# Retention scan state: full-size `state` buffer replaced by in-place products in a deeper `zz` ring with a small `carry` tile, and deeper `vg`/`uu` rings

A Trainium2 kernel in raw Bass, reviewed for correctness before it was run.

## The reference

~~~python
import numpy as np
import jax
import jax.numpy as jnp
def _softmax(x, axis=-1):
    return jax.nn.softmax(x, axis=axis)
def _gelu(x):
    return jax.nn.gelu(x, approximate=True)
def _silu(x):
    return jax.nn.silu(x)
def _sigmoid(x):
    return jax.nn.sigmoid(x)
def _layernorm(x, axis=-1, eps=1e-05):
    m = jnp.mean(x, axis=axis, keepdims=True)
    v = jnp.var(x, axis=axis, keepdims=True)
    return (x - m) / jnp.sqrt(v + eps)
def _scatter_add(tgt, idx, src, axis=0):
    return tgt.at[idx].add(src)
def _segment_sum(src, seg, n):
    return jax.ops.segment_sum(src, seg, n)
kernel_name = 'mk_lm_tower_d1_tok_ids1024_r4_026ec1'
def setup_inputs(seed: int=0):
    np.random.seed(seed)
    _w = jnp.asarray
    def _rec_inputs():
        import jax
        import jax.numpy as jnp
        _rk = jax.random.key(seed)
        x = jax.random.randint(jax.random.fold_in(_rk, 1), (2, 1024), 0, 12564, jnp.int32)
        return x
    x = _rec_inputs()
    def _L0_tok_setup():
        import jax, jax.numpy as jnp
        import numpy as np
        VOCAB, DIM, N_DOM, EXP = (50257, 256, 8, 32)
        B, S = (4, 1024)
        key = jax.random.key(seed)
        k1, k2, k3, k4, k5, k6 = jax.random.split(key, 6)
        token_ids = jax.random.randint(k1, (B, S), 0, VOCAB, dtype=jnp.int32)
        dom = jax.random.randint(k2, (VOCAB,), 0, N_DOM, dtype=jnp.int32)
        routed = jax.random.uniform(k3, (VOCAB,)) < 0.2
        domain_map = jnp.where(routed, dom, jnp.int32(-1))
        emb_table = jax.random.normal(k4, (VOCAB, DIM), dtype=jnp.float32) * 0.02
        lim_e = 0.1 * np.sqrt(6.0 / (DIM + EXP))
        lim_p = 0.1 * np.sqrt(6.0 / (EXP + DIM))
        W_exp = jax.random.uniform(k5, (N_DOM, EXP, DIM), minval=-lim_e, maxval=lim_e, dtype=jnp.float32)
        W_proj = jax.random.uniform(k6, (N_DOM, DIM, EXP), minval=-lim_p, maxval=lim_p, dtype=jnp.float32)
        return {'token_ids': token_ids, 'domain_map': domain_map, 'emb_table': emb_table, 'W_exp': W_exp, 'W_proj': W_proj}
    _L0_tok_all = _L0_tok_setup()
    _L0_tok_in = {k: v for k, v in _L0_tok_all.items() if k in ('domain_map', 'emb_table', 'W_exp', 'W_proj')}
    del _L0_tok_all
    def _L0_attn_setup():
        import jax, jax.numpy as jnp
        import numpy as np
        import math
        B, L, D, H = (4, 1024, 256, 16)
        d = D // H
        def _stp_forward(x, Wqkv_w, Wqkv_b, out_w, out_b, W_static, Lambda_raw, Gamma):
            b, l, dm = x.shape
            scale = 1.0 / math.sqrt(d)
            qkv = x @ Wqkv_w.T + Wqkv_b
            qkv = qkv.reshape(b, l, 3, H, d)
            qkv = jnp.transpose(qkv, (2, 0, 3, 1, 4))
            q, k, v = (qkv[0], qkv[1], qkv[2])
            k = k * scale
            retention = 1.0 - jax.nn.sigmoid(Lambda_raw)
            qs = jnp.moveaxis(q, 2, 0)
            ks_ = jnp.moveaxis(k, 2, 0)
            vs = jnp.moveaxis(v, 2, 0)
            def step(state, qkv_t):
                q_t, k_t, v_t = qkv_t
                hebbian = jnp.einsum('bhi,bhj->bhij', v_t, k_t)
                state = retention[None] * state + Gamma[None] * hebbian
                y_t = jnp.einsum('bhij,bhj->bhi', W_static[None] + state, q_t)
                return (state, y_t)
            state0 = jnp.zeros((b, H, d, d), dtype=x.dtype)
            _, ys = jax.lax.scan(step, state0, (qs, ks_, vs))
            y = jnp.transpose(ys, (1, 0, 2, 3)).reshape(b, l, dm)
            return y @ out_w.T + out_b
        key = jax.random.key(seed)
        ks = jax.random.split(key, 8)
        s = 0.02
        x = jax.random.normal(ks[0], (B, L, D), dtype=jnp.float32)
        Wqkv_w = jax.random.normal(ks[1], (3 * D, D), dtype=jnp.float32) * s
        Wqkv_b = jnp.zeros((3 * D,), dtype=jnp.float32)
        out_w = jax.random.normal(ks[2], (D, D), dtype=jnp.float32) * s
        out_b = jnp.zeros((D,), dtype=jnp.float32)
        W_static = jax.random.normal(ks[3], (H, d, d), dtype=jnp.float32) * s
        Lambda_raw = jax.random.uniform(ks[4], (H, d, d), dtype=jnp.float32, minval=-3.0, maxval=3.0)
        g = 0.5 / math.sqrt(d)
        Gamma = jax.random.uniform(ks[5], (H, d, d), dtype=jnp.float32, minval=-g, maxval=g)
        return {'x': x, 'Wqkv_w': Wqkv_w, 'Wqkv_b': Wqkv_b, 'out_w': out_w, 'out_b': out_b, 'W_static': W_static, 'Lambda_raw': Lambda_raw, 'Gamma': Gamma}
    _L0_attn_all = _L0_attn_setup()
    _L0_attn_in = {k: v for k, v in _L0_attn_all.items() if k in ('Wqkv_w', 'Wqkv_b', 'out_w', 'out_b', 'W_static', 'Lambda_raw', 'Gamma')}
    del _L0_attn_all
    def _L0_ffn_setup():
        import jax, jax.numpy as jnp
        import numpy as np
        QMAX = 127.0
        EPS = 1e-08
        def _quantize_per_token(x):
            amax = jnp.clip(jnp.max(jnp.abs(x), axis=-1, keepdims=True), EPS, None)
            scale = amax / QMAX
            x_q = jnp.clip(jnp.round(x / scale), -128, 127)
            return (x_q, scale)
        def _quantize_per_channel(w):
            amax = jnp.clip(jnp.max(jnp.abs(w), axis=-1, keepdims=True), EPS, None)
            scale = amax / QMAX
            w_q = jnp.clip(jnp.round(w / scale), -128, 127)
            return (w_q, scale)
        key = jax.random.key(seed)
        k1, k2, k3 = jax.random.split(key, 3)
        B, S, DIN, DOUT = (8, 1024, 256, 256)
        x = jax.random.normal(k1, (B, S, DIN), dtype=jnp.float32)
        weight = jax.random.normal(k2, (DOUT, DIN), dtype=jnp.float32) * 0.02
        bias = jax.random.normal(k3, (DOUT,), dtype=jnp.float32)
        return {'x': x, 'weight': weight, 'bias': bias}
    _L0_ffn_all = _L0_ffn_setup()
    _L0_ffn_in = {k: v for k, v in _L0_ffn_all.items() if k in ('weight', 'bias')}
    del _L0_ffn_all
    return {'x': x, 'L0_tok_domain_map': _L0_tok_in['domain_map'], 'L0_tok_emb_table': _L0_tok_in['emb_table'], 'L0_tok_W_exp': _L0_tok_in['W_exp'], 'L0_tok_W_proj': _L0_tok_in['W_proj'], 'L0_attn_Wqkv_w': _L0_attn_in['Wqkv_w'], 'L0_attn_Wqkv_b': _L0_attn_in['Wqkv_b'], 'L0_attn_out_w': _L0_attn_in['out_w'], 'L0_attn_out_b': _L0_attn_in['out_b'], 'L0_attn_W_static': _L0_attn_in['W_static'], 'L0_attn_Lambda_raw': _L0_attn_in['Lambda_raw'], 'L0_attn_Gamma': _L0_attn_in['Gamma'], 'L0_ffn_weight': _L0_ffn_in['weight'], 'L0_ffn_bias': _L0_ffn_in['bias']}
def reference(x, L0_tok_domain_map, L0_tok_emb_table, L0_tok_W_exp, L0_tok_W_proj, L0_attn_Wqkv_w, L0_attn_Wqkv_b, L0_attn_out_w, L0_attn_out_b, L0_attn_W_static, L0_attn_Lambda_raw, L0_attn_Gamma, L0_ffn_weight, L0_ffn_bias):
    import jax
    import jax.numpy as jnp
    def _L0_tok_ref(token_ids, domain_map, emb_table, W_exp, W_proj):
        import jax, jax.numpy as jnp
        import numpy as np
        VOCAB, DIM, N_DOM, EXP = (50257, 256, 8, 32)
        B, S = (4, 1024)
        base = emb_table[token_ids]
        dom = domain_map[token_ids]
        out = base
        n_domains = W_exp.shape[0]
        for d in range(n_domains):
            mask = (dom == d)[..., None].astype(base.dtype)
            expanded = jnp.einsum('bsd,ed->bse', base, W_exp[d])
            corr = jnp.einsum('bse,de->bsd', expanded, W_proj[d])
            out = out + 0.1 * corr * mask
        return out
    def _L0_attn_ref(x, Wqkv_w, Wqkv_b, out_w, out_b, W_static, Lambda_raw, Gamma):
        import jax, jax.numpy as jnp
        import numpy as np
        import math
        B, L, D, H = (4, 1024, 256, 16)
        d = D // H
        def _stp_forward(x, Wqkv_w, Wqkv_b, out_w, out_b, W_static, Lambda_raw, Gamma):
            b, l, dm = x.shape
            scale = 1.0 / math.sqrt(d)
            qkv = x @ Wqkv_w.T + Wqkv_b
            qkv = qkv.reshape(b, l, 3, H, d)
            qkv = jnp.transpose(qkv, (2, 0, 3, 1, 4))
            q, k, v = (qkv[0], qkv[1], qkv[2])
            k = k * scale
            retention = 1.0 - jax.nn.sigmoid(Lambda_raw)
            qs = jnp.moveaxis(q, 2, 0)
            ks_ = jnp.moveaxis(k, 2, 0)
            vs = jnp.moveaxis(v, 2, 0)
            def step(state, qkv_t):
                q_t, k_t, v_t = qkv_t
                hebbian = jnp.einsum('bhi,bhj->bhij', v_t, k_t)
                state = retention[None] * state + Gamma[None] * hebbian
                y_t = jnp.einsum('bhij,bhj->bhi', W_static[None] + state, q_t)
                return (state, y_t)
            state0 = jnp.zeros((b, H, d, d), dtype=x.dtype)
            _, ys = jax.lax.scan(step, state0, (qs, ks_, vs))
            y = jnp.transpose(ys, (1, 0, 2, 3)).reshape(b, l, dm)
            return y @ out_w.T + out_b
        return _stp_forward(x, Wqkv_w, Wqkv_b, out_w, out_b, W_static, Lambda_raw, Gamma)
    def _L0_ffn_ref(x, weight, bias):
        import jax, jax.numpy as jnp
        import numpy as np
        QMAX = 127.0
        EPS = 1e-08
        def _quantize_per_token(x):
            amax = jnp.clip(jnp.max(jnp.abs(x), axis=-1, keepdims=True), EPS, None)
            scale = amax / QMAX
            x_q = jnp.clip(jnp.round(x / scale), -128, 127)
            return (x_q, scale)
        def _quantize_per_channel(w):
            amax = jnp.clip(jnp.max(jnp.abs(w), axis=-1, keepdims=True), EPS, None)
            scale = amax / QMAX
            w_q = jnp.clip(jnp.round(w / scale), -128, 127)
            return (w_q, scale)
        B, S, DIN = x.shape
        w_q, w_scale = _quantize_per_channel(weight.astype(jnp.float32))
        x_flat = x.reshape(-1, DIN).astype(jnp.float32)
        x_q, x_scale = _quantize_per_token(x_flat)
        out = jnp.matmul(x_q, w_q.T) * x_scale * w_scale.T
        out = out.reshape(B, S, -1) + bias
        return out.astype(x.dtype)
    h = _L0_tok_ref(x, L0_tok_domain_map, L0_tok_emb_table, L0_tok_W_exp, L0_tok_W_proj)
    h = h + _L0_attn_ref(_layernorm(h, axis=-1), L0_attn_Wqkv_w, L0_attn_Wqkv_b, L0_attn_out_w, L0_attn_out_b, L0_attn_W_static, L0_attn_Lambda_raw, L0_attn_Gamma)
    h = h + _L0_ffn_ref(_layernorm(h, axis=-1), L0_ffn_weight, L0_ffn_bias)
    return h
_drawn_inputs = setup_inputs
def setup_inputs(seed=0):
    import zlib
    import numpy as np
    out = dict(_drawn_inputs(seed))
    spreads = {'L0_attn_Wqkv_b': (0.0, 0.8), 'L0_attn_out_b': (0.0, 2.0)}
    factors = {'L0_tok_W_exp': 56.125,
     'L0_tok_W_proj': 57.013,
     'L0_attn_Lambda_raw': 8.0,
     'L0_attn_Gamma': 8.0,
     'L0_attn_W_static': 64.0,
     'L0_ffn_weight': 5.826}
    for name, (base, spread) in spreads.items():
        noise = np.random.default_rng([zlib.crc32(name.encode()), seed]).standard_normal(out[name].shape)
        drawn = base * np.exp(spread * noise) if base else spread * noise
        out[name] = jnp.asarray(drawn.astype(out[name].dtype))
    for name, factor in factors.items():
        out[name] = (out[name] * factor).astype(out[name].dtype)
    return out
~~~

## The kernel before

This version passed the check below.

~~~python
from contextlib import ExitStack
import numpy as np
import concourse.bass as bass
from concourse import mybir
from concourse.alu_op_type import AluOpType as ALU
F32 = mybir.dt.float32
BF16 = mybir.dt.bfloat16
I32 = mybir.dt.int32
ACT = mybir.ActivationFunctionType
AX = mybir.AxisListType
P = 128
BATCH, SEQ, DIM, HEADS, HD = 2, 1024, 256, 16, 16
TOKENS = BATCH * SEQ
NTILE = TOKENS // P
T = 512
TT = T // P
NC = TOKENS // T
KD = DIM // P
HG = HEADS * HD // P
UNITS = HG * HD
NB = 4
NA = HD // NB
PARTS = 3
NDOM, EXP = 8, 32
ROUND = 12582912.0
QMAX, QEPS, LNEPS = 127.0, 1e-8, 1e-5
LAG = 8
LEAD = 4
NVR, NVG, NU, NZ = 2, 4, 4, 8
FRONT, BACK, OWN = 1, -1, 0
PE_PLAN = [(0, OWN, "q", 1), (5, BACK, "attn", 0), (5.5, BACK, "attn", 1), (7, FRONT, "base_t", 0),
           (7.5, FRONT, "base_t", 1), (8.5, FRONT, "expand", 0), (9.2, FRONT, "expand", 1), (10, BACK, "xq_t", 0),
           (10.5, BACK, "xq_t", 1), (12, BACK, "ffn", 0), (12.5, BACK, "ffn", 1), (13, FRONT, "masked_t", 0),
           (13.5, FRONT, "masked_t", 1), (14.5, FRONT, "corr", 0), (15.2, FRONT, "corr", 1), (18, FRONT, "xhat_t", 0),
           (18.5, FRONT, "xhat_t", 1), (19.5, FRONT, "v", 0), (20.1, FRONT, "v", 1), (21, FRONT, "v_less", 0), (21.2, FRONT, "v_less", 1), (22, FRONT, "v_less2", 0),
           (22.2, FRONT, "v_less2", 1), (22.5, FRONT, "k", 0), (23.5, FRONT, "k", 1), (24.5, FRONT, "q", 0)]
ACT_PLAN = [(1, OWN, "q", 1), (4, BACK, "y", 1), (5.5, BACK, "attn", 0), (6, BACK, "attn", 1), (6.4, BACK, "sqrt2", 0), (6.8, BACK, "sqrt2", 1), (7.3, BACK, "xhat2", 0), (7.7, BACK, "xhat2", 1),
            (7.5, FRONT, "base_t", 0), (8, FRONT, "base_t", 1), (9, BACK, "quant", 0), (9.4, BACK, "quant", 1), (10.5, BACK, "xq_t", 0),
            (11, BACK, "xq_t", 1), (13.8, FRONT, "masked_t", 0), (14.2, FRONT, "masked_t", 1),
            (15, FRONT, "corr", 0), (15.6, FRONT, "corr", 1), (16.4, FRONT, "sqrt1", 0), (16.8, FRONT, "sqrt1", 1), (17.3, FRONT, "xhat", 0), (17.7, FRONT, "xhat", 1), (18.5, FRONT, "xhat_t", 0),
            (19, FRONT, "xhat_t", 1), (20, OWN, "y", 0), (20.4, FRONT, "v_hi", 0), (21, FRONT, "v_hi", 1),
            (21.5, FRONT, "v_mid", 0), (22, FRONT, "v_mid", 1), (22.5, FRONT, "v_lo", 0), (23, FRONT, "v_lo", 1), (23.2, FRONT, "k", 0), (24.4, FRONT, "k", 1),
            (25.5, FRONT, "q", 0)]
DVE_PLAN = [(6, BACK, "stat2", 0), (6.3, BACK, "stat2", 1), (7, BACK, "rstd2", 0), (7.4, BACK, "rstd2", 1), (8, BACK, "amax", 0), (8.4, BACK, "amax", 1),
            (9.3, FRONT, "mask", 0), (9.8, FRONT, "mask", 1), (13, BACK, "out", 0), (13.4, BACK, "out", 1),
            (15.2, FRONT, "stat1", 0), (16, FRONT, "stat1", 1), (17, FRONT, "rstd1", 0), (17.4, FRONT, "rstd1", 1)]
POOL_PLAN = [(-30, FRONT, "gather", 0), (-29, FRONT, "gather", 1), (-28, FRONT, "gather", 2), (-27, FRONT, "gather", 3), (-25, FRONT, "domain", 0), (-24, FRONT, "domain", 1), (-23, FRONT, "domain", 2), (-22, FRONT, "domain", 3), (9, BACK, "bias", 0)]
PE_SETUP = [(5, "w_t", 0), (5.5, "w_t", 1)]
ACT_SETUP = [(10, "bo_hi", 0), (12, "bo_mid", 0), (14, "bo_lo", 0), (4, "w_round", 0), (6, "w_hi", 0), (9, "w_mid", 0)]
DVE_SETUP = [(11, "bo_less", 0), (13, "bo_less2", 0), (3, "w_amax", 0), (5, "w_deq", 0), (7, "w_res", 0), (10, "w_lo", 0)]
def calendar(plan, setup, lead):
    at = {}
    for phase in range(-1, NC + 1):
        for tau, kind, name, half in plan:
            c = phase + kind
            if 0 <= c < NC:
                when = tau + phase * UNITS + lead
                at.setdefault(int(when // 1), []).append((when, name, c, half))
    for tau, name, half in setup:
        at.setdefault(int(tau + lead), []).append((tau + lead, name, 0, half))
    return {slot: [entry[1:] for entry in sorted(todo)] for slot, todo in at.items()}
def tower_kernel(nc, ids, domain_map, table, w_exp, w_proj, w_q, w_k, w_v, b_q, b_k, b_v, w_o, b_o,
                 static, lam, gam, w_f, b_f, dom_of_col, ident, first_rows, sel_v, sel_y, out):
    pe_at = calendar(PE_PLAN, PE_SETUP, LEAD)
    act_at = calendar(ACT_PLAN, ACT_SETUP, LEAD)
    dve_at = calendar(DVE_PLAN, DVE_SETUP, 0)
    pool_at = calendar(POOL_PLAN, [], 0)
    SLOTS = range(-3 * UNITS, (NC + 1) * UNITS)
    uses = [key for slot in SLOTS for key in pe_at.get(slot, []) if not key[0].startswith("v_less")]
    use = {key: (n % 2, n // 2) for n, key in enumerate(uses)}
    def unit(g):
        c, n = divmod(g, UNITS)
        hg, m = divmod(n, HD)
        return c, n, hg, m % NA, m // NA
    with ExitStack() as ctx:
        def sb(name, shape, dt=F32):
            return ctx.enter_context(nc.sbuf_tensor(name, shape, dt))
        def ps(name, shape, dt=F32):
            return ctx.enter_context(nc.psum_tensor(name, shape, dt))
        def sem(name):
            return ctx.enter_context(nc.semaphore(name))
        ids_sb = sb("ids_sb", [P, NTILE], I32)
        wexp = sb("wexp", [P, KD, NDOM * EXP])
        wproj = sb("wproj", [P, KD, DIM])
        wq = sb("wq", [P, KD, DIM])
        wk = sb("wk", [P, KD, DIM])
        wv = sb("wv", [P, KD, DIM])
        wo = sb("wo", [P, HG, DIM])
        wf = sb("wf", [P, KD, DIM])
        wf_parts = sb("wf_parts", [P, PARTS, KD, DIM], BF16)
        bq = sb("bq", [P, HG])
        bk = sb("bk", [P, HG])
        bk4 = sb("bk4", [P, HG])
        bv = sb("bv", [P, HG])
        bo = sb("bo", [P, DIM])
        bf = sb("bf", [P, DIM])
        wst = sb("wst", [P, HG, P])
        lam_sb = sb("lam_sb", [P, UNITS])
        gam_sb = sb("gam_sb", [P, UNITS])
        domcol = sb("domcol", [P, NDOM * EXP])
        idf = sb("idf", [P, P])
        idb = sb("idb", [P, P], BF16)
        rows32 = sb("rows32", [PARTS * 32, P])
        rows = sb("rows", [PARTS * 32, P], BF16)
        bo_part = sb("bo_part", [P, PARTS - 1, DIM], BF16)
        bo_rows = sb("bo_rows", [PARTS * 32, DIM], BF16)
        neg_idb = sb("neg_idb", [P, P], BF16)
        selv32 = sb("selv32", [P, NB, P])
        selv = sb("selv", [P, NB, P], BF16)
        sely = sb("sely", [P, NB, 32])
        rnd = sb("rnd", [P, 1])
        rnd_neg = sb("rnd_neg", [P, 1])
        dom_i = sb("dom_i", [P, NTILE], I32)
        dom_f = sb("dom_f", [P, NTILE])
        tok = sb("tok", [P, NTILE, DIM])
        emb_t = sb("emb_t", [P, KD, T])
        act_t = sb("act_t", [P, KD, T])
        masked = sb("masked", [P, TT, DIM])
        tmp_f = sb("tmp_f", [P, TT, DIM])
        tmp_b = sb("tmp_b", [P, TT, DIM])
        xq = sb("xq", [P, TT, DIM], BF16)
        xq_t = sb("xq_t", [P, KD, T], BF16)
        kk = sb("kk", [P, 2, HG, T])
        q_sb = sb("q_sb", [P, HG, T])
        v_part = [sb(f"v_part{p}", [P, HG, T], BF16) for p in range(PARTS)]
        v_rows = sb("v_rows", [PARTS * 32, 2, HG, NA, T], BF16)
        y_t = sb("y_t", [P, HG, T])
        vg = sb("vg", [P, NVG, T])
        uu = sb("uu", [P, NU, T])
        state = sb("state", [P, UNITS, T])
        zz = sb("zz", [P, NZ, T])
        bn = sb("bn", [P, 2, TT, 6])
        mv = sb("mv", [P, 2, TT, 2])
        ve = sb("ve", [P, 2, TT])
        sd = sb("sd", [P, 2, TT])
        nr = sb("nr", [P, 2, 4, TT])
        rstd = sb("rstd", [P, 2, TT])
        nmr = sb("nmr", [P, 2, TT])
        am = sb("am", [P, TT])
        xs = sb("xs", [P, TT])
        xinv = sb("xinv", [P, TT])
        wam = sb("wam", [P, KD])
        ws = sb("ws", [P, KD])
        winv = sb("winv", [P, KD])
        vr_ps = ps("vr_ps", [P, NVR, T])
        q_ps = ps("q_ps", [P, HG, T])
        y_ps = ps("y_ps", [P, T])
        scr = ps("scr", [P, 2, T])
        r_ps = ps("r_ps", [P, T])
        scr_two = [scr[:, i, :].rearrange("p (b d) -> p b d", b=2) for i in range(2)]
        scr_bf = [scr[:, i, 0:T // 2].bitcast(BF16).rearrange("p (k t) -> p k t", k=KD) for i in range(2)]
        s_ids = sem("s_ids")
        s_w_tok, s_w_tok2, s_w_qkv, s_w_unit, s_w_back = (sem(n) for n in ("s_w_tok", "s_w_tok2", "s_w_qkv", "s_w_unit", "s_w_back"))
        s_base = [[sem(f"s_base{c}_{h}") for h in range(2)] for c in range(NC)]
        s_dom = [sem(f"s_dom{c}") for c in range(NC)]
        s_const = sem("s_const")
        s_cast = sem("s_cast")
        s_sig = sem("s_sig")
        s_ret = sem("s_ret")
        s_full = [sem("s_full0"), sem("s_full1")]
        s_free = [sem("s_free0"), sem("s_free1")]
        s_var = [sem("s_var1"), sem("s_var2")]
        s_sqrt = [sem("s_sqrt1"), sem("s_sqrt2")]
        s_rstd = [sem("s_rstd1"), sem("s_rstd2")]
        s_xhat = [sem("s_xhat1"), sem("s_xhat2")]
        s_vleft = [sem("s_vleft0"), sem("s_vleft1")]
        s_vpart = [sem("s_vhi"), sem("s_vmid")]
        s_vrows = [sem(f"s_vrows{p}") for p in range(PARTS)]
        s_amax = sem("s_amax")
        s_round = sem("s_round")
        s_xq = sem("s_xq")
        s_h2b = sem("s_h2b")
        s_stored = sem("s_stored")
        s_vr = sem("s_vr")
        s_vg = sem("s_vg")
        s_u = sem("s_u")
        s_scan = sem("s_scan")
        s_z = sem("s_z")
        s_y = sem("s_y")
        s_yt = sem("s_yt")
        s_bo = sem("s_bo")
        s_wq = sem("s_wq")
        s_dve = sem("s_dve")
        def filled(eng, name, c, h):
            bank, before = use[name, c, h]
            eng.wait_ge(s_full[bank], before + 1)
            return bank
        def taken(eng, name, c, h):
            bank, before = use[name, c, h]
            eng.wait_ge(s_free[bank], before + 1)
        block = ctx.enter_context(nc.Block())
        @block.sync
        def _(sp):
            sp.dma_start(ids_sb[:], ids).then_inc(s_ids, 16)
            for dst, src in ((idf, ident), (wexp, w_exp), (domcol, dom_of_col)):
                sp.dma_start(dst[:], src).then_inc(s_w_tok, 16)
            sp.dma_start(wproj[:], w_proj).then_inc(s_w_tok2, 16)
            for dst, src in ((wv, w_v), (bv, b_v), (wk, w_k), (bk, b_k), (wq, w_q), (bq, b_q)):
                sp.dma_start(dst[:], src).then_inc(s_w_qkv, 16)
            for dst, src in ((lam_sb, lam), (gam_sb, gam), (wst, static), (selv32, sel_v), (sely, sel_y)):
                sp.dma_start(dst[:], src).then_inc(s_w_unit, 16)
            for dst, src in ((wf, w_f), (wo, w_o), (bo, b_o), (rows32, first_rows), (bf, b_f)):
                sp.dma_start(dst[:], src).then_inc(s_w_back, 16)
            out_v = out.rearrange("b (c t p) d -> (b c) p t d", c=2 * SEQ // T, p=P)
            def move_v(c):
                if c >= 2:
                    sp.wait_ge(s_vr, UNITS * (c - 1))
                for p in range(PARTS):
                    if p < PARTS - 1:
                        sp.wait_ge(s_vpart[p], HG * (c + 1))
                    else:
                        taken(sp, "v", c, 0)
                        taken(sp, "v", c, 1)
                    for a in range(NA):
                        sp.dma_start(v_rows[32 * p:32 * p + 32, c % 2, :, a, :],
                                     v_part[p][32 * a:32 * a + 32, :, :]).then_inc(s_vrows[p], 16)
            def store(c):
                for h in range(2):
                    taken(sp, "ffn", c, h)
                    sp.dma_start(out_v[2 * c + h], tok[:, TT * c + 2 * h:TT * c + 2 * h + 2, :]).then_inc(s_stored, 16)
            move_v(0)
            for c in range(1, NC):
                if c >= 2:
                    store(c - 2)
                move_v(c)
            store(NC - 2)
            store(NC - 1)
            sp.wait_ge(s_stored, 16 * 2 * NC)
        @block.gpsimd
        def _(pool):
            pool.wait_ge(s_ids, 16)
            def gather(c, t):
                ix = bass.IndirectOffsetOnAxis(ap=ids_sb[:, TT * c + t:TT * c + t + 1], axis=0)
                pool.indirect_dma_start(tok[:, TT * c + t, :], None, table, ix).then_inc(s_base[c][t // 2], 16)
            def domain(c, t):
                ix = bass.IndirectOffsetOnAxis(ap=ids_sb[:, TT * c + t:TT * c + t + 1], axis=0)
                pool.indirect_dma_start(dom_i[:, TT * c + t:TT * c + t + 1], None, domain_map, ix)\
                    .then_inc(s_dom[c], 16)
            def bias(c, _):
                pool.wait_ge(s_xhat[1], 2 * c + 2)
                if c == 0:
                    pool.wait_ge(s_w_back, 80)
                h = tok[:, TT * c:TT * c + TT, :]
                pool.tensor_tensor(h, h, bf[:].rearrange("p (o d) -> p o d", o=1).to_broadcast([P, TT, DIM]),
                                   ALU.add).then_inc(s_h2b, 1)
            stage = {"gather": gather, "domain": domain, "bias": bias}
            for slot in SLOTS:
                if 0 <= slot < NC * UNITS:
                    c, n, hg, a, b = unit(slot)
                    if n == 0:
                        taken(pool, "k", c, 0)
                        taken(pool, "k", c, 1)
                    pool.wait_ge(s_vg, slot + 1)
                    if slot >= NU:
                        pool.wait_ge(s_scan, slot - NU + 1)
                    pool.tensor_tensor(uu[:, slot % NU, :], vg[:, slot % NVG, :], kk[:, c % 2, hg, :],
                                       ALU.mult).then_inc(s_u, 1)
                for name, c, h in pool_at.get(slot, []):
                    stage[name](c, h)
        @block.scalar
        def _(act):
            act.wait_ge(s_w_tok, 48)
            act.activation(idb[:], idf[:], ACT.Copy).then_inc(s_cast, 1)
            act.wait_ge(s_w_unit, 80)
            act.activation(lam_sb[:], lam_sb[:], ACT.Sigmoid).then_inc(s_sig, 1)
            act.activation(selv[:], selv32[:], ACT.Copy)
            act.activation(neg_idb[:], idf[:], ACT.Copy, scale=-1.0).then_inc(s_cast, 1)
            act.wait_ge(s_w_tok2, 16)
            act.activation(wproj[:], wproj[:], ACT.Copy, scale=0.1).then_inc(s_cast, 1)
            act.wait_ge(s_w_qkv, 96)
            act.activation(bk4[:], bk[:], ACT.Copy, scale=0.25).then_inc(s_cast, 1)
            act.wait_ge(s_cast, 4)
            def evacuate(name, dst, reader):
                def step(c, h):
                    bank = filled(act, name, c, h)
                    if c >= 1 and reader:
                        filled(act, reader[0], c - 1, h if reader[1] is None else reader[1])
                    act.activation(dst[:, :, T // 2 * h:T // 2 * (h + 1)], scr_two[bank], ACT.Copy)\
                       .then_inc(s_free[bank], 1)
                return step
            def residual(name):
                def step(c, h):
                    bank = filled(act, name, c, h)
                    act.activation(tok[:, TT * c + 2 * h:TT * c + 2 * h + 2, :], scr_two[bank], ACT.Copy)\
                       .then_inc(s_free[bank], 1)
                return step
            def q(c, hg):
                bank = filled(act, "q", c, hg)
                if c >= 1:
                    act.wait_ge(s_y, (UNITS * (c - 1) + HD * (hg + 1)) // NA)
                act.activation(q_sb[:, hg, :], scr[:, bank, :], ACT.Identity, bias=bq[:, hg:hg + 1])
                act.activation(q_ps[:, hg, :], scr[:, bank, :], ACT.Identity, bias=bq[:, hg:hg + 1])\
                   .then_inc(s_free[bank], 1)
            def v_part_of(p):
                def step(c, hg):
                    bank = filled(act, "v", c, hg)
                    if p:
                        act.wait_ge(s_vleft[p - 1], HG * c + hg + 1)
                    if c >= 1 and hg == 0:
                        act.wait_ge(s_vrows[p], 16 * NA * c)
                        if c == 1:
                            act.wait_ge(s_vr, HD)
                    act.activation(v_part[p][:, hg, :], scr[:, bank, :], ACT.Identity, bias=bv[:, hg:hg + 1])\
                       .then_inc(s_free[bank] if p == PARTS - 1 else s_vpart[p], 1)
                return step
            def k(c, hg):
                bank = filled(act, "k", c, hg)
                if c >= 2:
                    act.wait_ge(s_u, UNITS * (c - 1))
                act.activation(kk[:, c % 2, hg, :], scr[:, bank, :], ACT.Identity, bias=bk4[:, hg:hg + 1],
                               scale=HD ** -0.5).then_inc(s_free[bank], 1)
            def y(c, hg):
                act.wait_ge(s_y, (UNITS * c + HD * (hg + 1)) // NA)
                if c >= 1:
                    filled(act, "attn", c - 1, 1)
                act.activation(y_t[:, hg, :], y_ps[:], ACT.Copy).then_inc(s_yt, 1)
            def sqrt(n):
                def step(c, h):
                    act.wait_ge(s_var[n], 2 * c + h + 1)
                    two = slice(2 * h, 2 * h + 2)
                    act.activation(sd[:, n, two], ve[:, n, two], ACT.Sqrt).then_inc(s_sqrt[n], 1)
                return step
            def xhat(n, dst):
                def step(c, h):
                    if n == 0 and c >= 1:
                        filled(act, "xhat_t", c - 1, h)
                    act.wait_ge(s_rstd[n], 2 * c + h + 1)
                    for t in (2 * h, 2 * h + 1):
                        last = act.activation(dst[:, t, :], tok[:, TT * c + t, :], ACT.Identity,
                                              bias=nmr[:, n, t:t + 1], scale=rstd[:, n, t:t + 1])
                    last.then_inc(s_xhat[n], 1)
                return step
            def quant(c, h):
                act.wait_ge(s_amax, 2 * c + h + 1)
                for t in (2 * h, 2 * h + 1):
                    last = act.activation(tmp_b[:, t, :], tmp_b[:, t, :], ACT.Identity, bias=rnd[:],
                                          scale=xinv[:, t:t + 1])
                last.then_inc(s_round, 1)
                act.wait_ge(s_round, 2 * c + h + 1)
                if c >= 1:
                    filled(act, "xq_t", c - 1, h)
                two = slice(2 * h, 2 * h + 2)
                act.activation(xq[:, two, :], tmp_b[:, two, :], ACT.Identity, bias=rnd_neg[:]).then_inc(s_xq, 1)
            def xq_evac(c, h):
                bank = filled(act, "xq_t", c, h)
                if c >= 1:
                    filled(act, "ffn", c - 1, h)
                act.activation(xq_t[:, :, T // 2 * h:T // 2 * (h + 1)], scr_bf[bank], ACT.Copy)\
                   .then_inc(s_free[bank], 1)
            def bo_hi(*_):
                act.wait_ge(s_w_back, 80)
                act.activation(rows[:], rows32[:], ACT.Copy)
                act.activation(bo_part[:, 0, :], bo[:], ACT.Copy).then_inc(s_bo, 1)
            def bo_mid(*_):
                act.wait_ge(s_bo, 2)
                act.activation(bo_rows[0:32, :], bo_part[0:32, 0, :], ACT.Copy)
                act.activation(bo_rows[32:64, :], bo[32:64, :], ACT.Copy)
                act.activation(bo_part[:, 1, :], bo[:], ACT.Copy).then_inc(s_bo, 1)
            def bo_lo(*_):
                act.wait_ge(s_bo, 4)
                act.activation(bo_rows[64:96, :], bo[64:96, :], ACT.Copy).then_inc(s_bo, 1)
            def w_round(*_):
                act.wait_ge(s_wq, 1)
                for k_ in range(KD):
                    last = act.activation(wf[:, k_, :], wf[:, k_, :], ACT.Identity, bias=rnd[:],
                                          scale=winv[:, k_:k_ + 1])
                last.then_inc(s_wq, 1)
            def w_hi(*_):
                for k_ in range(KD):
                    bank = filled(act, "w_t", 0, k_)
                    last = act.activation(wf_parts[:, 0, k_, :], scr[:, bank, 0:DIM], ACT.Copy)
                last.then_inc(s_wq, 1)
            def w_mid(*_):
                taken(act, "w_t", 0, 0)
                taken(act, "w_t", 0, 1)
                act.activation(wf_parts[:, 1], wf[:], ACT.Copy).then_inc(s_wq, 1)
            stage = {"base_t": evacuate("base_t", emb_t, ("corr", None)), "masked_t": evacuate("masked_t", emb_t, None),
                     "xhat_t": evacuate("xhat_t", act_t, ("q", 1)),
                     "corr": residual("corr"), "attn": residual("attn"),
                     "q": q, "v_hi": v_part_of(0), "v_mid": v_part_of(1), "v_lo": v_part_of(2), "k": k, "y": y, "sqrt1": sqrt(0),
                     "sqrt2": sqrt(1), "xhat": xhat(0, tmp_f), "xhat2": xhat(1, tmp_b), "quant": quant,
                     "xq_t": xq_evac, "w_round": w_round, "bo_hi": bo_hi, "bo_mid": bo_mid, "bo_lo": bo_lo, "w_hi": w_hi, "w_mid": w_mid}
            for slot in SLOTS:
                if 0 <= slot < NC * UNITS:
                    act.wait_ge(s_vr, slot + 1)
                    if slot >= NVG:
                        act.wait_ge(s_u, slot - NVG + 1)
                    n = slot % UNITS
                    act.activation(vg[:, slot % NVG, :], vr_ps[:, slot % NVR, :], ACT.Copy,
                                   scale=gam_sb[:, n:n + 1]).then_inc(s_vg, 1)
                for name, c, h in act_at.get(slot, []):
                    stage[name](c, h)
        @block.vector
        def _(dve):
            chain = [0]
            def link(ins):
                chain[0] += 1
                ins.then_inc(s_dve, 1)
                dve.wait_ge(s_dve, chain[0])
            dve.memset(rnd[:], ROUND)
            dve.memset(rnd_neg[:], -ROUND).then_inc(s_const, 1)
            dve.wait_ge(s_sig, 1)
            dve.tensor_scalar(r_ps[:, 0:UNITS], lam_sb[:], -1.0, 1.0, ALU.mult, ALU.add).then_inc(s_ret, 1)
            def mask(c, h):
                if h == 0:
                    dve.wait_ge(s_dom[c], 16 * TT)
                    link(dve.tensor_copy(dom_f[:, TT * c:TT * c + TT], dom_i[:, TT * c:TT * c + TT]))
                bank = filled(dve, "expand", c, h)
                if c >= 1:
                    filled(dve, "masked_t", c - 1, h)
                for i in range(2):
                    t = 2 * h + i
                    last = dve.scalar_tensor_tensor(masked[:, t, :], domcol[:], dom_f[:, TT * c + t:TT * c + t + 1],
                                                    scr_two[bank][:, i, :], ALU.is_equal, ALU.mult)
                last.then_inc(s_free[bank], 1)
            def stats(n, name):
                def step(c, h):
                    taken(dve, name, c, h)
                    for t in (2 * h, 2 * h + 1):
                        last = dve.bn_stats(bn[:, n, t, :], tok[:, TT * c + t, :])
                    link(last)
                    for t in (2 * h, 2 * h + 1):
                        last = dve.bn_aggr(mv[:, n, t, :], bn[:, n, t, :])
                    link(last)
                    two = slice(2 * h, 2 * h + 2)
                    dve.tensor_scalar(ve[:, n, two], mv[:, n, two, 1], LNEPS, None, ALU.add).then_inc(s_var[n], 1)
                return step
            def rsqrt(n):
                def step(c, h):
                    dve.wait_ge(s_sqrt[n], 2 * c + h + 1)
                    two = slice(2 * h, 2 * h + 2)
                    r0, sq, vs, fix = (nr[:, n, i, two] for i in range(4))
                    link(dve.reciprocal(r0, sd[:, n, two]))
                    link(dve.tensor_tensor(sq, r0, r0, ALU.mult))
                    link(dve.tensor_tensor(vs, sq, ve[:, n, two], ALU.mult))
                    link(dve.tensor_scalar(fix, vs, -0.5, 1.5, ALU.mult, ALU.add))
                    link(dve.tensor_tensor(rstd[:, n, two], r0, fix, ALU.mult))
                    dve.scalar_tensor_tensor(nmr[:, n, two], mv[:, n, two, 0], -1.0, rstd[:, n, two], ALU.mult,
                                             ALU.mult).then_inc(s_rstd[n], 1)
                return step
            def amax(c, h):
                dve.wait_ge(s_xhat[1], 2 * c + h + 1)
                two = slice(2 * h, 2 * h + 2)
                link(dve.tensor_reduce(am[:, two], tmp_b[:, two, :], AX.X, ALU.max, apply_absolute_value=True))
                link(dve.tensor_scalar(xs[:, two], am[:, two], QEPS, 1.0 / QMAX, ALU.max, ALU.mult))
                dve.reciprocal(xinv[:, two], xs[:, two]).then_inc(s_amax, 1)
            def finish(c, h):
                bank = filled(dve, "ffn", c, h)
                if h == 0:
                    dve.wait_ge(s_h2b, c + 1)
                for i in range(2):
                    t = 2 * h + i
                    x = tok[:, TT * c + t, :]
                    last = dve.scalar_tensor_tensor(x, scr_two[bank][:, i, :], xs[:, t:t + 1], x, ALU.mult, ALU.add)
                last.then_inc(s_free[bank], 1)
            def bo_less(*_):
                dve.wait_ge(s_bo, 1)
                dve.tensor_tensor(bo[:], bo[:], bo_part[:, 0, :], ALU.subtract).then_inc(s_bo, 1)
            def bo_less2(*_):
                dve.wait_ge(s_bo, 3)
                dve.tensor_tensor(bo[:], bo[:], bo_part[:, 1, :], ALU.subtract).then_inc(s_bo, 1)
            def w_amax(*_):
                dve.wait_ge(s_w_back, 80)
                link(dve.tensor_reduce(wam[:], wf[:], AX.X, ALU.max, apply_absolute_value=True))
                link(dve.tensor_scalar(ws[:], wam[:], QEPS, 1.0 / QMAX, ALU.max, ALU.mult))
                dve.reciprocal(winv[:], ws[:]).then_inc(s_wq, 1)
            def w_deq(*_):
                dve.wait_ge(s_wq, 2)
                for k_ in range(KD):
                    last = dve.tensor_scalar(wf[:, k_, :], wf[:, k_, :], -ROUND, ws[:, k_:k_ + 1], ALU.add, ALU.mult)
                last.then_inc(s_wq, 1)
            def w_res(*_):
                dve.wait_ge(s_wq, 4)
                for k_ in range(KD):
                    bank = filled(dve, "w_t", 0, k_)
                    dve.tensor_tensor(wf[:, k_, :], scr[:, bank, 0:DIM], wf_parts[:, 0, k_, :], ALU.subtract)\
                       .then_inc(s_free[bank], 1)
            def w_lo(*_):
                dve.wait_ge(s_wq, 5)
                dve.tensor_tensor(wf_parts[:, 2], wf[:], wf_parts[:, 1], ALU.subtract).then_inc(s_wq, 1)
            def scan(g):
                c, n, hg, a, b = unit(g)
                dve.wait_ge(s_u, g + 1)
                start = 0.0 if c % (SEQ // T) == 0 else state[:, n, T - 1:T]
                dve.tensor_tensor_scan(state[:, n, :], r_ps[:, n:n + 1].to_broadcast([P, T]), uu[:, g % NU, :],
                                       start, ALU.mult, ALU.add).then_inc(s_scan, 1)
            def product(g):
                c, n, hg, a, b = unit(g)
                if n % HD == 0:
                    taken(dve, "q", c, hg)
                dve.wait_ge(s_scan, g + 2)
                if g >= NZ:
                    dve.wait_ge(s_y, (g + 1 - NZ) // NA + 1)
                q = q_ps[:, hg, :].rearrange("p (o t) -> p o t", o=1).to_broadcast([P, 2, T])
                dve.tensor_tensor(zz[:, g % NZ:g % NZ + 2, :], state[:, n:n + 2, :], q, ALU.mult).then_inc(s_z, 1)
            stage = {"mask": mask, "stat1": stats(0, "corr"), "rstd1": rsqrt(0), "stat2": stats(1, "attn"),
                     "rstd2": rsqrt(1), "amax": amax, "out": finish, "w_amax": w_amax, "bo_less": bo_less, "bo_less2": bo_less2, "w_deq": w_deq,
                     "w_res": w_res, "w_lo": w_lo}
            dve.wait_ge(s_w_tok, 48)
            for slot in SLOTS:
                if 0 <= slot < NC * UNITS:
                    if slot == 0:
                        dve.wait_ge(s_ret, 1)
                    scan(slot)
                if 2 < slot <= NC * UNITS + 1 and slot % 2:
                    product(slot - 3)
                for name, c, h in dve_at.get(slot, []):
                    stage[name](c, h)
        @block.tensor
        def _(pe):
            def scratch(name, c, h):
                bank, before = use[name, c, h]
                if before:
                    pe.wait_ge(s_free[bank], before)
                return bank
            def transposes(name, src, wait, ident_, view):
                def step(c, h):
                    bank = scratch(name, c, h)
                    wait(c, h)
                    for i in range(2):
                        for k_ in range(KD):
                            last = pe.transpose(view[bank][:, k_, P * i:P * i + P],
                                                src(c, 2 * h + i)[:, P * k_:P * k_ + P], ident_[:])
                    last.then_inc(s_full[bank], 1)
                return step
            def token_major(name, weight):
                def step(c, h):
                    bank = scratch(name, c, h)
                    if (name, c, h) == ("corr", 0, 0):
                        pe.wait_ge(s_cast, 3)
                    for i in range(2):
                        t = 2 * h + i
                        for k_ in range(KD):
                            last = pe.matmul(scr_two[bank][:, i, :], emb_t[:, k_, P * t:P * t + P], weight[:, k_, :],
                                             start=(k_ == 0), stop=(k_ == KD - 1 and name == "expand"))
                        if name == "corr":
                            last = pe.matmul(scr_two[bank][:, i, :], idf[:], tok[:, TT * c + t, :], start=False, stop=True)
                    last.then_inc(s_full[bank], 1)
                return step
            def channel_major(name, weight):
                def step(c, hg):
                    bank = scratch(name, c, hg)
                    if c == 0:
                        pe.wait_ge(s_w_qkv, 96)
                    for k_ in range(KD):
                        last = pe.matmul(scr[:, bank, :], weight[:, k_, P * hg:P * hg + P], act_t[:, k_, :],
                                         start=(k_ == 0), stop=(k_ == KD - 1))
                    last.then_inc(s_full[bank], 1)
                return step
            def v(c, hg):
                bank = scratch("v", c, hg)
                if c == 0:
                    pe.wait_ge(s_w_qkv, 96)
                for k_ in range(KD):
                    last = pe.matmul(scr[:, bank, :], wv[:, k_, P * hg:P * hg + P], act_t[:, k_, :],
                                     start=(k_ == 0), stop=(k_ == KD - 1))
                last.then_inc(s_full[bank], 1)
            def v_less(p):
                def step(c, hg):
                    bank, _ = use["v", c, hg]
                    pe.wait_ge(s_vpart[p], HG * c + hg + 1)
                    pe.matmul(scr[:, bank, :], neg_idb[:], v_part[p][:, hg, :], start=False, stop=True,
                              skip_group_check=True).then_inc(s_vleft[p], 1)
                return step
            def attn(c, h):
                bank = scratch("attn", c, h)
                pe.wait_ge(s_yt, HG * (c + 1))
                if c == 0:
                    pe.wait_ge(s_w_back, 80)
                    pe.wait_ge(s_bo, 5)
                for i in range(2):
                    t = 2 * h + i
                    x = scr_two[bank][:, i, :]
                    pe.matmul(x, rows[:], bo_rows[:], start=True, stop=False)
                    pe.matmul(x, idf[:], tok[:, TT * c + t, :], start=False, stop=False)
                    for hg in range(HG):
                        last = pe.matmul(x, y_t[:, hg, P * t:P * t + P], wo[:, hg, :],
                                         start=False, stop=(hg == HG - 1))
                last.then_inc(s_full[bank], 1)
            def ffn(c, h):
                bank = scratch("ffn", c, h)
                if c == 0:
                    pe.wait_ge(s_wq, 6)
                taken(pe, "xq_t", c, h)
                for i in range(2):
                    t = 2 * h + i
                    for n in range(PARTS * KD):
                        p, k_ = n // KD, n % KD
                        last = pe.matmul(scr_two[bank][:, i, :], xq_t[:, k_, P * t:P * t + P], wf_parts[:, p, k_, :],
                                         start=(n == 0), stop=(n == PARTS * KD - 1))
                last.then_inc(s_full[bank], 1)
            def w_t(_, k_):
                bank = scratch("w_t", 0, k_)
                pe.wait_ge(s_wq, 3)
                for o in range(KD):
                    last = pe.transpose(scr[:, bank, P * o:P * o + P], wf[:, o, P * k_:P * k_ + P], idf[:])
                last.then_inc(s_full[bank], 1)
            stage = {"base_t": transposes("base_t", lambda c, t: tok[:, TT * c + t, :],
                                          lambda c, h: pe.wait_ge(s_base[c][h], 16 * 2), idf, scr_two),
                     "expand": token_major("expand", wexp),
                     "masked_t": transposes("masked_t", lambda c, t: masked[:, t, :],
                                            lambda c, h: taken(pe, "expand", c, h), idf, scr_two),
                     "corr": token_major("corr", wproj),
                     "xhat_t": transposes("xhat_t", lambda c, t: tmp_f[:, t, :],
                                          lambda c, h: pe.wait_ge(s_xhat[0], 2 * c + h + 1), idf, scr_two),
                     "v": v, "v_less": v_less(0), "v_less2": v_less(1), "k": channel_major("k", wk), "q": channel_major("q", wq),
                     "xq_t": transposes("xq_t", lambda c, t: xq[:, t, :], lambda c, h: pe.wait_ge(s_xq, 2 * c + h + 1),
                                        idb, scr_bf),
                     "attn": attn, "ffn": ffn, "w_t": w_t}
            operand = {"expand": "base_t", "corr": "masked_t", "v": "xhat_t", "k": "xhat_t", "q": "xhat_t"}
            def spread(g):
                c, n, hg, a, b = unit(g)
                if n % HD == 0 and g > 0:
                    for p in range(PARTS):
                        pe.wait_ge(s_vrows[p], 16 * NA * (c + 1))
                if g >= NVR:
                    pe.wait_ge(s_vg, g - NVR + 1)
                if g < HD:
                    if g == 0:
                        taken(pe, "v", 0, 0)
                    rows_a = slice(32 * a, 32 * a + 32)
                    for p in range(PARTS):
                        last = pe.matmul(vr_ps[:, g % NVR, :], selv[rows_a, b, :], v_part[p][rows_a, 0, :],
                                         start=(p == 0), stop=(p == PARTS - 1))
                    last.then_inc(s_vr, 1)
                    return
                pe.matmul(vr_ps[:, g % NVR, :], selv[0:PARTS * 32, b, :], v_rows[:, c % 2, hg, a, :], start=True, stop=True)\
                  .then_inc(s_vr, 1)
            def collect(g):
                c, n, hg, a, b = unit(g)
                if n % HD == 0 and g > 0:
                    pe.wait_ge(s_yt, g // HD)
                if b == 0:
                    taken(pe, "q", c, hg)
                    pe.matmul(y_ps[:], wst[:, hg, :], q_sb[:, hg, :], start=True, stop=True)
                pe.wait_ge(s_z, (g + NA) // 2)
                for a in range(NA):
                    last = pe.matmul(y_ps[32 * a:32 * a + 32, :], sely[:, b, :], zz[:, (g + a) % NZ, :],
                                     start=False, stop=True, skip_group_check=True)
                last.then_inc(s_y, 1)
            pe.wait_ge(s_w_tok, 48)
            for slot in SLOTS:
                if slot == 0:
                    pe.wait_ge(s_cast, 4)
                if 0 <= slot < NC * UNITS:
                    spread(slot)
                g = slot - LAG - NA + 1
                if g >= 0 and g % NA == 0 and g < NC * UNITS:
                    collect(g)
                for name, c, h in pe_at.get(slot, []):
                    if name in ("v", "k", "q"):
                        taken(pe, operand[name], c, 0)
                        taken(pe, operand[name], c, 1)
                    elif name in operand:
                        taken(pe, operand[name], c, h)
                    stage[name](c, h)
def kernel(**inputs):
    import concourse.bacc as _bacc
    from concourse.bass_utils import run_bass_kernel_spmd as _run
    def halves(m):
        return m.reshape(KD, P, -1).transpose(1, 0, 2)
    g = {k: np.asarray(v) for k, v in inputs.items()}
    rows = np.arange(DIM).reshape(HG, P // HD, NA, NB).transpose(0, 2, 1, 3).reshape(-1)
    w_qkv, b_qkv = g["L0_attn_Wqkv_w"], g["L0_attn_Wqkv_b"]
    def per_unit(m):
        m = m.reshape(HG, P // HD, NA, NB, HD).transpose(1, 4, 0, 3, 2)
        return m.reshape(P, UNITS)
    h8 = np.arange(P) // HD
    sel_v = np.zeros((NA, P // HD, NB, NB, P), np.float32)
    sel_y = np.zeros((P, NB, P // HD, NB), np.float32)
    for b in range(NB):
        for h in range(P // HD):
            sel_v[:, h, b, b, h8 == h] = 1.0
            sel_y[h8 == h, b, h, b] = 1.0
    first_rows = np.zeros((PARTS * 32, P), np.float32)
    first_rows[::32] = 1.0
    static = np.zeros((P // HD, HD, HG, NA, P // HD, NB), np.float32)
    w = g["L0_attn_W_static"].reshape(HG, P // HD, NA, NB, HD)
    for h in range(P // HD):
        static[h, :, :, :, h, :] = w[:, h].transpose(3, 0, 1, 2)
    static = static.reshape(P, HG, P)
    arrays = {
        "ids": g["x"].reshape(NTILE, P).T,
        "domain_map": g["L0_tok_domain_map"].reshape(-1, 1),
        "table": g["L0_tok_emb_table"],
        "w_exp": halves(g["L0_tok_W_exp"].reshape(NDOM * EXP, DIM).T),
        "w_proj": halves(g["L0_tok_W_proj"].transpose(0, 2, 1).reshape(NDOM * EXP, DIM)),
        "w_q": halves(w_qkv[:DIM].T),
        "w_k": halves(w_qkv[DIM:2 * DIM].T),
        "w_v": halves(w_qkv[2 * DIM:][rows].T),
        "b_q": b_qkv[:DIM].reshape(HG, P).T,
        "b_k": b_qkv[DIM:2 * DIM].reshape(HG, P).T,
        "b_v": b_qkv[2 * DIM:][rows].reshape(HG, P).T,
        "w_o": halves(g["L0_attn_out_w"].T[rows]),
        "b_o": np.broadcast_to(g["L0_attn_out_b"], (P, DIM)),
        "static": static,
        "lam": per_unit(g["L0_attn_Lambda_raw"]),
        "gam": per_unit(g["L0_attn_Gamma"]),
        "w_f": halves(g["L0_ffn_weight"]),
        "b_f": np.broadcast_to(g["L0_ffn_bias"], (P, DIM)),
        "dom_of_col": np.broadcast_to(np.arange(NDOM * EXP, dtype=np.float32) // EXP, (P, NDOM * EXP)),
        "ident": np.eye(P, dtype=np.float32),
        "first_rows": first_rows,
        "sel_v": sel_v.reshape(P, NB, P),
        "sel_y": sel_y.reshape(P, NB, 32),
    }
    nc = _bacc.Bacc("TRN2", target_bir_lowering=False, num_devices=1)
    args = {}
    for name, a in arrays.items():
        arrays[name] = a = np.ascontiguousarray(a)
        args[name] = nc.dram_tensor(f"in_{name}", a.shape, mybir.dt.from_np(a.dtype), kind="ExternalInput").ap()
    out = nc.dram_tensor("out_h", (BATCH, SEQ, DIM), F32, kind="ExternalOutput").ap()
    tower_kernel(nc, out=out, **args)
    r = _run(nc, [{f"in_{name}": a for name, a in arrays.items()}], core_ids=[0])
    return r.results[0]["out_h"]
~~~

## The change

The change drops the `[P, UNITS, T]` state buffer. Each scan writes its 512 states straight into a slot of the `zz` ring, and the product with q then overwrites that slot in place. Only the last column of each unit is kept in a `[P, UNITS]` `carry` tile, so that the second half of a sequence can start from it. The freed SBUF goes into deeper rings (`vg` and `uu` at 8 slots, `zz` at 16), which lets the engines run further apart.

~~~diff
--- before.py
+++ after.py
@@ -25,9 +25,9 @@
 ROUND = 12582912.0
 QMAX, QEPS, LNEPS = 127.0, 1e-8, 1e-5
 LAG = 8
 LEAD = 4
-NVR, NVG, NU, NZ = 2, 4, 4, 8
+NVR, NVG, NU, NZ = 2, 8, 8, 16
 FRONT, BACK, OWN = 1, -1, 0
 PE_PLAN = [(0, OWN, "q", 1), (5, BACK, "attn", 0), (5.5, BACK, "attn", 1), (7, FRONT, "base_t", 0),
            (7.5, FRONT, "base_t", 1), (8.5, FRONT, "expand", 0), (9.2, FRONT, "expand", 1), (10, BACK, "xq_t", 0),
            (10.5, BACK, "xq_t", 1), (12, BACK, "ffn", 0), (12.5, BACK, "ffn", 1), (13, FRONT, "masked_t", 0),
@@ -126,9 +126,9 @@
         v_rows = sb("v_rows", [PARTS * 32, 2, HG, NA, T], BF16)
         y_t = sb("y_t", [P, HG, T])
         vg = sb("vg", [P, NVG, T])
         uu = sb("uu", [P, NU, T])
-        state = sb("state", [P, UNITS, T])
+        carry = sb("carry", [P, UNITS])
         zz = sb("zz", [P, NZ, T])
         bn = sb("bn", [P, 2, TT, 6])
         mv = sb("mv", [P, 2, TT, 2])
         ve = sb("ve", [P, 2, TT])
@@ -174,8 +174,9 @@
         s_vr = sem("s_vr")
         s_vg = sem("s_vg")
         s_u = sem("s_u")
         s_scan = sem("s_scan")
+        s_carry = sem("s_carry")
         s_z = sem("s_z")
         s_y = sem("s_y")
         s_yt = sem("s_yt")
         s_bo = sem("s_bo")
@@ -392,8 +393,9 @@
                     stage[name](c, h)
         @block.vector
         def _(dve):
             chain = [0]
+            saved = {}
             def link(ins):
                 chain[0] += 1
                 ins.then_inc(s_dve, 1)
                 dve.wait_ge(s_dve, chain[0])
@@ -480,25 +482,36 @@
                 dve.tensor_tensor(wf_parts[:, 2], wf[:], wf_parts[:, 1], ALU.subtract).then_inc(s_wq, 1)
             def scan(g):
                 c, n, hg, a, b = unit(g)
                 dve.wait_ge(s_u, g + 1)
-                start = 0.0 if c % (SEQ // T) == 0 else state[:, n, T - 1:T]
-                dve.tensor_tensor_scan(state[:, n, :], r_ps[:, n:n + 1].to_broadcast([P, T]), uu[:, g % NU, :],
+                if g >= NZ:
+                    dve.wait_ge(s_y, (g - NZ) // NA + 1)
+                start = 0.0 if c % (SEQ // T) == 0 else carry[:, n:n + 1]
+                dve.tensor_tensor_scan(zz[:, g % NZ, :], r_ps[:, n:n + 1].to_broadcast([P, T]), uu[:, g % NU, :],
                                        start, ALU.mult, ALU.add).then_inc(s_scan, 1)
+            def keep(g):
+                c, n, hg, a, b = unit(g)
+                if (c + 1) % (SEQ // T):
+                    saved[g] = len(saved) + 1
+                    dve.wait_ge(s_scan, g + 2)
+                    dve.tensor_copy(carry[:, n:n + 2], zz[:, g % NZ:g % NZ + 2, T - 1]).then_inc(s_carry, 1)
             def product(g):
                 c, n, hg, a, b = unit(g)
                 if n % HD == 0:
                     taken(dve, "q", c, hg)
                 dve.wait_ge(s_scan, g + 2)
-                if g >= NZ:
-                    dve.wait_ge(s_y, (g + 1 - NZ) // NA + 1)
+                x = zz[:, g % NZ:g % NZ + 2, :]
+                if (c + 1) % (SEQ // T):
+                    dve.wait_ge(s_carry, saved[g])
                 q = q_ps[:, hg, :].rearrange("p (o t) -> p o t", o=1).to_broadcast([P, 2, T])
-                dve.tensor_tensor(zz[:, g % NZ:g % NZ + 2, :], state[:, n:n + 2, :], q, ALU.mult).then_inc(s_z, 1)
+                dve.tensor_tensor(x, x, q, ALU.mult).then_inc(s_z, 1)
             stage = {"mask": mask, "stat1": stats(0, "corr"), "rstd1": rsqrt(0), "stat2": stats(1, "attn"),
                      "rstd2": rsqrt(1), "amax": amax, "out": finish, "w_amax": w_amax, "bo_less": bo_less, "bo_less2": bo_less2, "w_deq": w_deq,
                      "w_res": w_res, "w_lo": w_lo}
             dve.wait_ge(s_w_tok, 48)
             for slot in SLOTS:
+                if 2 < slot <= NC * UNITS + 1 and slot % 2:
+                    keep(slot - 3)
                 if 0 <= slot < NC * UNITS:
                     if slot == 0:
                         dve.wait_ge(s_ret, 1)
                     scan(slot)
~~~

## The check

The check is the build for the chip, then a run in the instruction-level simulator with its race detector on. The run must end, and the outputs must be finite and agree with the reference within bounds. The ways it can end:

A. it passes
B. a data race: two accesses to the same memory (SBUF, PSUM or DRAM) that nothing orders, a PSUM bank conflict among them
C. a semaphore race: a wait that different increments can meet, or an increment or clear that is not ordered with a wait and can change what the wait sees
D. deadlock or hang: instructions wait on each other for ever, whether the build finds the cycle, the simulator stops, or the run times out
E. NaN or inf turns up in an output or on the way
F. wrong values: finite, but they differ from the reference by more than the check allows
G. a read of memory that was never written or still holds another tile's data, or an access out of bounds
H. the build refuses the kernel: no space, an operand or instruction that the hardware rules do not allow, or a check of the builder such as low-precision accumulation
I. the chip stops the program with an error

## The review, before the run

Constants used below: UNITS = 32, NC = 4, NA = 4, SEQ // T = 2. Each collect covers four units and raises `s_y` once.

**Reuse of a `zz` slot.** This is the riskiest place, because four kinds of instruction now touch a slot.
- `scan(g)` writes slot g % 16 after `dve.wait_ge(s_y, (g - NZ) // NA + 1)`. For g = 16..19 the value is 1, which means collect(0) has read slots 0..3. For g = 20 it is 2. The arithmetic is exact.
- That collect had waited for `s_z >= (g + NA) // 2`, so both products of the group were finished. The chain scan, product, matmul, next scan is closed by semaphores.

**Scan against product.** `product(g)` waits for `s_scan >= g + 2`, so scans g and g+1 have landed. It reads and writes the same access pattern, with q in PSUM as its only PSUM operand. The slice `g % NZ:g % NZ + 2` never wraps, because g is even and NZ is 16.

**`keep` against product.** `product` destroys the final state, so the copy must come first.
- `keep(slot - 3)` stands at the top of the same slot and waits for `s_scan >= g + 2`. `product` then waits for `s_carry >= saved[g]`.
- `saved` counts 1..16 over c = 0 and 17..32 over c = 2. Each wait follows its increment in program order.
- For c = 1 and c = 3, both `keep` and the wait are skipped by the same test.

**`carry` read by a later scan.** `scan` has no `s_carry` wait of its own. The Trainium skill's VectorE page says that issue order alone does not make a same-engine read-after-write safe, so this needs a wait somewhere.
- The wait is in `product`. For n = 0 it runs at slot 3, and the reader is scan(32) at slot 32. For n = 30 it runs at slot 33, and the reader is scan(62). Vector has always passed the wait first.
- In the other direction, `keep` in c = 2 overwrites what scans of c = 1 read, and its `s_scan` wait covers those scans.
- c = 0 and c = 2 start from 0.0, so nothing unwritten is read.

**Deadlock.** Previously product(8) at slot 11 waited for `s_y >= 1`. Now scan(16) at slot 16 does. In general the wait for collect j moves from Vector slot 4j+11 to 4j+16, while the PE still issues that collect at slot 4j+11. The `s_u` and `s_scan` ring waits are looser too. The only other new waits are on Vector's own earlier instructions. Waits that are only loosened or self-satisfied cannot add a cycle to a program that already ended.

**What the tight rings might have protected silently.**
- `kk` is guarded by `act.wait_ge(s_u, UNITS * (c - 1))`.
- `q_sb` and `q_ps` are guarded by the `s_y` wait in `q`; `s_y` follows the products that read `q_ps`.
- `y_ps` is guarded by `s_yt` and `vr_ps` by `s_vg`.
- `v_part` and `v_rows` are guarded by `s_vrows` and `s_vr`.
- `vg` slot reuse waits for `s_u >= slot - 7`, and `uu` reuse for `s_scan >= slot - 7`. Both are right for 8 slots.

None of these relied on the old depths.

**Semaphores.** `s_carry` is raised and awaited by Vector only. The increments per event on `s_y`, `s_z`, `s_scan` and `s_u` have not changed.

**Space and shapes.** `state` frees 64 KiB per partition. The rings add 8 + 8 + 16 KiB and `carry` adds 128 bytes, so usage falls by about 32 KiB. `tensor_copy` takes `[P, 2]` from a `[P, 2]` slice with a step of 512, the same form as the existing `mv[:, n, two, 0]`. `carry[:, n:n + 1]` is the same `[P, 1]` fp32 operand as before. PSUM stays at eight banks.

**Numerics.** The scan still produces fp32 in SBUF, the carried value is copied as fp32, and the products are the same.

**Least trust.** The ordering of `carry` into the next chunk's scan deserves the least trust, because its wait sits in a different function. The slot numbers close it.

Chances: A 93%, B 3%, C 0.5%, D 1%, E 0.5%, F 1%, G 0.5%, H 0.4%, I 0.1%.

Forecast: A

## The result

The version passed the check.

## An earlier try

An earlier version of this change failed with a data race:

~~~text
RaceCondition: Single-core race (core 0)
WRITE(zz) without proper synchronization with prior op READ(zz) which is DVE instruction #35, but this WRITE is only synchronized with DVE instructions through #32.
Prior Instruction I-1517 : DVE TensorCopy wait:S[s_scan]>=2 out=[dt.float32@carry_set:[[32, 128], [1, 2]]] in=[dt.float32@zz_set+511:[[8192, 128], [512, 2]]] 
Current Instruction I-1518 : DVE TensorTensor out=[dt.float32@zz_set:[[8192, 128], [1, 1024]]] in=[dt.float32@zz_set:[[8192, 128], [1, 1024]], dt.float32@q_ps_set:[[1024, 128], [0, 2], [1, 512]]] op=AluOpType.mult  update:S[s_z]++1
~~~

From that version to this one:

~~~diff
--- before.py
+++ after.py
@@ -175,6 +175,7 @@
         s_vg = sem("s_vg")
         s_u = sem("s_u")
         s_scan = sem("s_scan")
+        s_carry = sem("s_carry")
         s_z = sem("s_z")
         s_y = sem("s_y")
         s_yt = sem("s_yt")
@@ -393,6 +394,7 @@
         @block.vector
         def _(dve):
             chain = [0]
+            saved = {}
             def link(ins):
                 chain[0] += 1
                 ins.then_inc(s_dve, 1)
@@ -486,6 +488,12 @@
                 start = 0.0 if c % (SEQ // T) == 0 else carry[:, n:n + 1]
                 dve.tensor_tensor_scan(zz[:, g % NZ, :], r_ps[:, n:n + 1].to_broadcast([P, T]), uu[:, g % NU, :],
                                        start, ALU.mult, ALU.add).then_inc(s_scan, 1)
+            def keep(g):
+                c, n, hg, a, b = unit(g)
+                if (c + 1) % (SEQ // T):
+                    saved[g] = len(saved) + 1
+                    dve.wait_ge(s_scan, g + 2)
+                    dve.tensor_copy(carry[:, n:n + 2], zz[:, g % NZ:g % NZ + 2, T - 1]).then_inc(s_carry, 1)
             def product(g):
                 c, n, hg, a, b = unit(g)
                 if n % HD == 0:
@@ -493,7 +501,7 @@
                 dve.wait_ge(s_scan, g + 2)
                 x = zz[:, g % NZ:g % NZ + 2, :]
                 if (c + 1) % (SEQ // T):
-                    dve.tensor_copy(carry[:, n:n + 2], x[:, :, T - 1])
+                    dve.wait_ge(s_carry, saved[g])
                 q = q_ps[:, hg, :].rearrange("p (o t) -> p o t", o=1).to_broadcast([P, 2, T])
                 dve.tensor_tensor(x, x, q, ALU.mult).then_inc(s_z, 1)
             stage = {"mask": mask, "stat1": stats(0, "corr"), "rstd1": rsqrt(0), "stat2": stats(1, "attn"),
@@ -501,6 +509,8 @@
                      "w_res": w_res, "w_lo": w_lo}
             dve.wait_ge(s_w_tok, 48)
             for slot in SLOTS:
+                if 2 < slot <= NC * UNITS + 1 and slot % 2:
+                    keep(slot - 3)
                 if 0 <= slot < NC * UNITS:
                     if slot == 0:
                         dve.wait_ge(s_ret, 1)
~~~

## Why

**The last column must be copied out before the product destroys it.** This pair decided the earlier try. There, `dve.tensor_copy(carry[:, n:n + 2], x[:, :, T - 1])` stood directly before `dve.tensor_tensor(x, x, q, ALU.mult)`, both on Vector, with no semaphore between them.

The race detector reported `WRITE(zz) without proper synchronization with prior op READ(zz) which is DVE instruction #35`. The write was ordered only `through #32`.

The numbers fit the code. The copy waits for `s_scan` >= 2, so it is the one for g = 0, at slot 3. Scans 1, 2 and 3 precede it and would be #32, #33 and #34. The old wait covers scans 0 and 1, hence nothing after #32.

The passing version makes the copy raise `s_carry`, and the product runs `dve.wait_ge(s_carry, saved[g])`. `keep` runs at the top of the slot, so `saved` is filled before the product looks it up. `saved` reaches 16 over c = 0 and 32 over c = 2, one increment per entry. In c = 1 and c = 3 the same test, `(c + 1) % (SEQ // T)`, skips both the copy and the wait.

**`carry` into the next chunk.** `scan` has no wait on `s_carry`, but the product's wait serves it too. For n = 30 that wait stands at slot 33, and the reader, scan(62), at slot 62. When c = 2 overwrites `carry`, `keep` waits for `s_scan` >= g + 2, which includes the c = 1 scans that read it.

**Reuse of a `zz` slot.** `scan` is now the first writer of a slot, so the ring wait moved there: `dve.wait_ge(s_y, (g - NZ) // NA + 1)`. Scan(16) waits for one `s_y`, which is collect(0). That collect first waits for `s_z` >= 2, the products of units 0 to 3. Left in `product`, that wait would have stood after the scan that now writes the slot first. Scan(16) also depends, through `s_u`, `s_vg` and `s_vr`, on spread(16), which the PE issues after collect(0); whether that chain alone would have passed is not run.

**No new cycle.** In Vector's order, product(12) stands at slot 15 and scan(16), the waiter, at slot 16. On the PE, collect(0), the holder, stands at slot 11. Of the products it awaits 0 and 2, issued at Vector slots 3 and 5; its other wait, `taken(pe, "q", c, hg)`, is unchanged. The earlier kernel waited for the same collect at Vector slot 11, so the wait has become later. The deeper `vg` and `uu` rings loosen their waits as well.

**Space and numerics.** `state` took 32 × 512 × 4 bytes, 64 KiB per partition. The rings add 32 KiB and `carry` 128 bytes. Scan, copy and product remain fp32.

**What the evidence does not settle.** The tool printed one race, on `zz`. In the earlier try `carry` also had no semaphore of its own, but whether the detector would have flagged its read by the later scan is not run. The Trainium skill's VectorE page describes stale reads after writes on one engine; it does not say whether this write after a read would lose a value. Whether moving the copy earlier would pass without the `s_carry` wait is not run.

## On a chip

The pass does not show chip timing, and no chip run is shown. The Trainium skill's VectorE page reports stale same-engine read-after-write when no semaphore stands between adjacent operations; by the code, the `s_carry` and `s_scan` waits cover that hazard for `carry` and `zz`.

## The review in hindsight

The forecast was right. The deciding step was "`keep` against product": it saw that the product destroys the final state, then matched `saved` to the increments of `s_carry` and checked the skipped chunks. That is the pair on which the earlier try failed. The slot count for `carry` (33 against 62) and the `s_y` count for slot reuse closed the other two races, and the comparison of Vector slots 4j+11 and 4j+16 closed the deadlock question.

One small flaw is the ranking. The review gave least trust to `carry` into the next chunk's scan, where some thirty slots and a wait separate the two. The tighter place is the copy and the in-place product within one slot, where one scan stands between them and `s_carry` is the wait that orders the overwrite after the read. The read-after-write rule it cited was rightly applied to `carry`; the `zz` hazard is a write after a read, which that rule does not cover.

## What to carry to other kernels

When a separate output buffer becomes an in-place update, list every earlier reader of the bytes now overwritten, readers on the same engine included. The race detector here did not accept program order on Vector as ordering for a write after a read; a semaphore raised by the reader and awaited before the writer passed. Move the ring's reuse wait to whichever instruction now writes the slot first, and recount its threshold.
